# Attention pipeline rework: double-buffered rope output, query scale moved into the exponential, three output slots, reordered Pool and PE periods, FFN scratch placed elsewhere

A Trainium2 kernel in raw Bass, reviewed for correctness before it was run.

## The reference

~~~python
import numpy as np
import jax
import jax.numpy as jnp
def _softmax(x, axis=-1):
    return jax.nn.softmax(x, axis=axis)
def _gelu(x):
    return jax.nn.gelu(x, approximate=True)
def _silu(x):
    return jax.nn.silu(x)
def _sigmoid(x):
    return jax.nn.sigmoid(x)
def _layernorm(x, axis=-1, eps=1e-05):
    m = jnp.mean(x, axis=axis, keepdims=True)
    v = jnp.var(x, axis=axis, keepdims=True)
    return (x - m) / jnp.sqrt(v + eps)
def _scatter_add(tgt, idx, src, axis=0):
    return tgt.at[idx].add(src)
def _segment_sum(src, seg, n):
    return jax.ops.segment_sum(src, seg, n)
kernel_name = 'mk_macaron_d1_jaxref_r8_55cd96'
def setup_inputs(seed: int=0):
    np.random.seed(seed)
    _w = jnp.asarray
    def _L0_attn_setup():
        import jax, jax.numpy as jnp
        import numpy as np
        DIM = 128
        HEADS = 16
        DIM_HEAD = 64
        NUM_FREQS = 16
        INNER = HEADS * DIM_HEAD
        def rotate_half(x):
            x1 = x[..., ::2]
            x2 = x[..., 1::2]
            return jnp.concatenate((-x2, x1), axis=-1)
        def rope_fourier_cache(seq_len, head_dim, num_freqs):
            freqs = 10000.0 ** (-jnp.arange(0, head_dim, 2, dtype=jnp.float32) / head_dim)
            pos = jnp.arange(seq_len, dtype=jnp.float32)[:, None]
            angles = pos * freqs
            sin = jnp.sin(angles)
            cos = jnp.cos(angles)
            sin = jnp.stack([sin, sin], axis=-1).reshape(seq_len, head_dim)
            cos = jnp.stack([cos, cos], axis=-1).reshape(seq_len, head_dim)
            ffreqs = jnp.arange(1, num_freqs + 1, dtype=jnp.float32)
            p = jnp.arange(seq_len, dtype=jnp.float32)[:, None]
            fourier = jnp.concatenate([jnp.sin(p * ffreqs), jnp.cos(p * ffreqs)], axis=-1)
            return (sin, cos, fourier)
        key = jax.random.key(seed)
        ks = jax.random.split(key, 6)
        b, n = (4, 256)
        x = jax.random.normal(ks[0], (b, n, DIM), dtype=jnp.float32)
        w_qkv = jax.random.normal(ks[1], (3 * INNER, DIM), dtype=jnp.float32) * DIM ** (-0.5)
        w_fproj = jax.random.normal(ks[2], (DIM_HEAD, 2 * NUM_FREQS), dtype=jnp.float32) * (2 * NUM_FREQS) ** (-0.5)
        b_fproj = jax.random.normal(ks[3], (DIM_HEAD,), dtype=jnp.float32) * 0.02
        w_out = jax.random.normal(ks[4], (DIM, INNER), dtype=jnp.float32) * INNER ** (-0.5)
        b_out = jax.random.normal(ks[5], (DIM,), dtype=jnp.float32) * 0.02
        return {'x': x, 'w_qkv': w_qkv, 'w_fproj': w_fproj, 'b_fproj': b_fproj, 'w_out': w_out, 'b_out': b_out}
    _L0_attn_in = _L0_attn_setup()
    def _L0_ffn_setup():
        import math
        import jax, jax.numpy as jnp
        import numpy as np
        B, S, H = (4, 256, 128)
        E, K, I = (8, 2, 128)
        NSH = 2
        CF, RSF = (1.25, 1.0)
        key = jax.random.key(seed)
        ks = jax.random.split(key, 8)
        w = lambda k, sh: jax.random.normal(k, sh, dtype=jnp.float32) * 0.02
        return {'hidden_states': jax.random.normal(ks[0], (B, S, H), dtype=jnp.float32), 'gate_w': w(ks[1], (E, H)), 'we_gate': w(ks[2], (E, I, H)), 'we_up': w(ks[3], (E, I, H)), 'we_down': w(ks[4], (E, H, I)), 'ws_gate': w(ks[5], (NSH * I, H)), 'ws_up': w(ks[6], (NSH * I, H)), 'ws_down': w(ks[7], (H, NSH * I))}
    _L0_ffn_in = _L0_ffn_setup()
    _d = {'L0_attn_x': _L0_attn_in['x'], 'L0_attn_w_qkv': _L0_attn_in['w_qkv'], 'L0_attn_w_fproj': _L0_attn_in['w_fproj'], 'L0_attn_b_fproj': _L0_attn_in['b_fproj'], 'L0_attn_w_out': _L0_attn_in['w_out'], 'L0_attn_b_out': _L0_attn_in['b_out'], 'L0_ffn_gate_w': _L0_ffn_in['gate_w'], 'L0_ffn_we_gate': _L0_ffn_in['we_gate'], 'L0_ffn_we_up': _L0_ffn_in['we_up'], 'L0_ffn_we_down': _L0_ffn_in['we_down'], 'L0_ffn_ws_gate': _L0_ffn_in['ws_gate'], 'L0_ffn_ws_up': _L0_ffn_in['ws_up'], 'L0_ffn_ws_down': _L0_ffn_in['ws_down']}
    _x0 = _d['L0_attn_x']
    _d['L0_attn_x'] = jax.random.normal(jax.random.fold_in(jax.random.key(seed), 1), (8, 512, 128), dtype=_x0.dtype)
    del _x0
    return _d
def reference(L0_attn_x, L0_attn_w_qkv, L0_attn_w_fproj, L0_attn_b_fproj, L0_attn_w_out, L0_attn_b_out, L0_ffn_gate_w, L0_ffn_we_gate, L0_ffn_we_up, L0_ffn_we_down, L0_ffn_ws_gate, L0_ffn_ws_up, L0_ffn_ws_down):
    def _L0_attn_ref(x, w_qkv, w_fproj, b_fproj, w_out, b_out):
        import jax, jax.numpy as jnp
        import numpy as np
        DIM = 128
        HEADS = 16
        DIM_HEAD = 64
        NUM_FREQS = 16
        INNER = HEADS * DIM_HEAD
        def rotate_half(x):
            x1 = x[..., ::2]
            x2 = x[..., 1::2]
            return jnp.concatenate((-x2, x1), axis=-1)
        def rope_fourier_cache(seq_len, head_dim, num_freqs):
            freqs = 10000.0 ** (-jnp.arange(0, head_dim, 2, dtype=jnp.float32) / head_dim)
            pos = jnp.arange(seq_len, dtype=jnp.float32)[:, None]
            angles = pos * freqs
            sin = jnp.sin(angles)
            cos = jnp.cos(angles)
            sin = jnp.stack([sin, sin], axis=-1).reshape(seq_len, head_dim)
            cos = jnp.stack([cos, cos], axis=-1).reshape(seq_len, head_dim)
            ffreqs = jnp.arange(1, num_freqs + 1, dtype=jnp.float32)
            p = jnp.arange(seq_len, dtype=jnp.float32)[:, None]
            fourier = jnp.concatenate([jnp.sin(p * ffreqs), jnp.cos(p * ffreqs)], axis=-1)
            return (sin, cos, fourier)
        b, n, _ = x.shape
        scale = DIM_HEAD ** (-0.5)
        qkv = x @ w_qkv.T
        q, k, v = jnp.split(qkv, 3, axis=-1)
        def to_heads(t):
            return t.reshape(b, n, HEADS, DIM_HEAD).transpose(0, 2, 1, 3)
        q, k, v = (to_heads(q), to_heads(k), to_heads(v))
        sin, cos, fourier = rope_fourier_cache(n, DIM_HEAD, NUM_FREQS)
        fenc = fourier @ w_fproj.T + b_fproj
        fenc = fenc[None, None]
        q = q * cos + rotate_half(q) * sin + fenc
        k = k * cos + rotate_half(k) * sin + fenc
        dots = jnp.einsum('bhid,bhjd->bhij', q, k) * scale
        attn = jax.nn.softmax(dots, axis=-1)
        out = jnp.einsum('bhij,bhjd->bhid', attn, v)
        out = out.transpose(0, 2, 1, 3).reshape(b, n, INNER)
        return out @ w_out.T + b_out
    def _L0_ffn_ref(hidden_states, gate_w, we_gate, we_up, we_down, ws_gate, ws_up, ws_down):
        import math
        import jax, jax.numpy as jnp
        import numpy as np
        B, S, H = (4, 256, 128)
        E, K, I = (8, 2, 128)
        NSH = 2
        CF, RSF = (1.25, 1.0)
        orig_shape = hidden_states.shape
        x = hidden_states.reshape(-1, H)
        N = x.shape[0]
        logits = x.astype(jnp.float32) @ gate_w.astype(jnp.float32).T
        scores = jax.nn.softmax(logits, axis=-1)
        topk_w, topk_idx = jax.lax.top_k(scores, K)
        topk_w = topk_w / (topk_w.sum(-1, keepdims=True) + 1e-20) * RSF
        capacity = math.ceil(CF * N * K / E)
        flat = topk_idx.reshape(-1)
        one_hot = jax.nn.one_hot(flat, E, dtype=jnp.int32)
        pos = jnp.cumsum(one_hot, axis=0) - 1
        pos_tok = jnp.take_along_axis(pos, flat[:, None], axis=1)[:, 0]
        keep = (pos_tok < capacity).reshape(N, K)
        topk_w = topk_w * keep.astype(topk_w.dtype)
        comb = jnp.zeros((N, E), jnp.float32).at[jnp.arange(N)[:, None], topk_idx].add(topk_w)
        g = jnp.einsum('nh,eih->nei', x, we_gate)
        u = jnp.einsum('nh,eih->nei', x, we_up)
        eo = jnp.einsum('nei,ehi->neh', jax.nn.silu(g) * u, we_down)
        y = jnp.einsum('neh,ne->nh', eo, comb)
        sh = jax.nn.silu(x @ ws_gate.T) * (x @ ws_up.T) @ ws_down.T
        return (y + sh).reshape(orig_shape)
    x = L0_attn_x
    x = x + 0.5 * _L0_ffn_ref(_layernorm(x, axis=-1), L0_ffn_gate_w, L0_ffn_we_gate, L0_ffn_we_up, L0_ffn_we_down, L0_ffn_ws_gate, L0_ffn_ws_up, L0_ffn_ws_down)
    x = x + _L0_attn_ref(_layernorm(x, axis=-1), L0_attn_w_qkv, L0_attn_w_fproj, L0_attn_b_fproj, L0_attn_w_out, L0_attn_b_out)
    x = x + 0.5 * _L0_ffn_ref(_layernorm(x, axis=-1), L0_ffn_gate_w, L0_ffn_we_gate, L0_ffn_we_up, L0_ffn_we_down, L0_ffn_ws_gate, L0_ffn_ws_up, L0_ffn_ws_down)
    return x
_drawn_inputs = setup_inputs
def setup_inputs(seed=0):
    import zlib
    import numpy as np
    out = dict(_drawn_inputs(seed))
    spreads = {}
    factors = {'L0_attn_b_fproj': 8.0,
     'L0_ffn_gate_w': 8.0,
     'L0_ffn_we_gate': 8.0,
     'L0_ffn_we_up': 8.0,
     'L0_ffn_we_down': 8.0,
     'L0_ffn_ws_gate': 7.103,
     'L0_ffn_ws_up': 7.023,
     'L0_ffn_ws_down': 7.053,
     'L0_attn_b_out': 2.684}
    for name, (base, spread) in spreads.items():
        noise = np.random.default_rng([zlib.crc32(name.encode()), seed]).standard_normal(out[name].shape)
        drawn = base * np.exp(spread * noise) if base else spread * noise
        out[name] = jnp.asarray(drawn.astype(out[name].dtype))
    for name, factor in factors.items():
        out[name] = (out[name] * factor).astype(out[name].dtype)
    return out
~~~

## The kernel before

This version passed the check below.

Parts that the change does not touch are left out, as marked.

~~~python
from contextlib import ExitStack
import concourse.bass as bass
from concourse import mybir
F32 = mybir.dt.float32
F32R = mybir.dt.float32r
BF16 = mybir.dt.bfloat16
I32 = mybir.dt.int32
ALU = mybir.AluOpType
ACT = mybir.ActivationFunctionType
AX = mybir.AxisListType
P = 128
B, T, D = 8, 512, 128
TT = T // P
HEADS, DH = 16, 64
INNER = HEADS * DH
PAIRS = HEADS // 2
NF = 32
E, NSH, TOPK = 8, 2, 2
GROUPS = NSH + E
CAPACITY = -(-5 * B * T * TOPK // (4 * E))
EPS = 1e-5
QSCALE = DH ** -0.5
QK = 2
NH = 5
SETS = 3
SPLIT3 = 3
RSQRT_MAGIC = 0x5F3759DF
NEWTON = 3
ROUTE_STEPS = 21
LN_STAGES = 7 + 3 * NEWTON
LN_STEPS = TT + 7 + 2 + 4 * NEWTON + TT - 1
# ... lines 32 to 42 left out
def macaron(nc, x, w_gate_up, w_down, gate_t, w_qk, w_v, w_out, b_out, fproj, bproj,
            rope, fourier, consts, consts_b, sel, rows, out):
    with ExitStack() as ctx:
        def sb(name, shape, dt=F32):
            return ctx.enter_context(nc.sbuf_tensor(name, shape, dt))
        def sem(name):
            return ctx.enter_context(nc.semaphore(name))
# ... lines 50 to 55 left out
        gate_hi = sb("gate_hi", [P, E], F32R)
        gate_lo = sb("gate_lo", [P, E], F32R)
        qk_hi = sb("qk_hi", [P, PAIRS, QK, P], F32R)
        qk_lo = sb("qk_lo", [P, PAIRS, QK, P], F32R)
        v_hi = sb("v_hi", [P, INNER], F32R)
        v_lo = sb("v_lo", [P, INNER], F32R)
        wo = sb("wo", [P, PAIRS, D])
        bo = sb("bo", [P, D])
        rope_t = sb("rope_t", [P, 2, T])
        fenc = sb("fenc", [P, 2, T])
        ident = sb("ident", [P, P])
        ident_b = sb("ident_b", [P, P], BF16)
        before_b = sb("before_b", [P, P], BF16)
        ones_b = sb("ones_b", [P, P], BF16)
        lower = sb("lower", [P, E, E])
        sel_b = sb("sel_b", [P, E, P], BF16)
        x2_hi = sb("x2_hi", [P, 2, T], F32R)
        x2_lo = sb("x2_lo", [P, 2, T], F32R)
        xn = sb("xn", [P, TT, D])
# ... lines 75 to 78 left out
        rs = sb("rs", [P, TT])
        rsi = sb("rsi", [P, TT], I32)
        nt = sb("nt", [P, 3, TT])
        work = sb("work", [P, 3 * 4096])
        v_all = work[:, 0:4096].rearrange("p (t n) -> p t n", t=TT)
        pt = work[:, 4096:].rearrange("p (g k n) -> p g k n", g=2, k=TT)
        st_qk = work[:, 0:PAIRS * QK * P].rearrange("p (a b n) -> p a b n", a=PAIRS, b=QK)
        st_v = work[:, 4096:4096 + INNER]
        st_gu = work[:, 4096 + INNER:4096 + INNER + 2 * GROUPS * P]
        o_t = sb("o_t", [P, 4, T])
        act_g, prod = o_t[:, 0:2, :], o_t[:, 2:4, :]
        comb_t = sb("comb_t", [P, T], BF16)
        route = sb("route", [P, 8, TT, E])
        rec_all = sb("rec_all", [P, 2, T])
        pairs = rec_all[:, 0].rearrange("p (n m) -> p n m", n=2)
        pair_gt, pair_ge = (pairs[:, n].rearrange("p (t a e) -> p t a e", t=TT, a=E) for n in range(2))
        small = sb("small", [P, 8, TT])
        mask_b = sb("mask_b", [P, TT, E], BF16)
        count_b = sb("count_b", [P, E], BF16)
        count = sb("count", [P, E])
        tile_n = sb("tile_n", [P, E])
        comb3 = sb("comb3", [P, TT, SPLIT3, E], BF16)
        qk_h = sb("qk_h", [P, SETS, QK, T], F32R)
        qk_l = sb("qk_l", [P, SETS, QK, T], F32R)
        hid_hi, hid_lo = qk_h[:, SETS - 1], qk_l[:, SETS - 1]
        turn = sb("turn", [P, QK, T])
        side = sb("side", [P, QK, T])
        side_turned = sb("side_turned", [P, QK, T])
        neg_max = sb("neg_max", [P, 2, P])
        own_rows = sb("own_rows", [P, TT])
        shift = sb("shift", [P, 2, T], F32R)
        ones_r = sb("ones_r", [P, P], F32R)
        ones_f = sb("ones_f", [P, 32])
        o_raw = sb("o_raw", [P, 2, T])
        den_rows = sb("den_rows", [P, T])
        den_c = sb("den_c", [P, 2, 2, TT])
        den_sum = sb("den_sum", [P, 2, TT])
        rec_c = sb("rec_c", [P, 2, 2, TT])
        den_d = nc.dram_tensor("den_d", (B * PAIRS, 4, T), F32).ap()
        rec_d = nc.dram_tensor("rec_d", (B * PAIRS, 2, T), F32).ap()
        st_down = work[:, 4096 + INNER + 2 * GROUPS * P:4096 + INNER + 3 * GROUPS * P]
        free = 4096 + INNER + 3 * GROUPS * P
        fourier_s, fproj_s = work[0:NF, free:free + T], work[0:NF, free + T:free + T + P]
        bproj_s = sb("bproj_s", [P, 1])
        banks = ctx.enter_context(nc.psum_tensor("banks", [P, 8, T], F32))
        bank = [banks[:, i, :] for i in range(8)]
# ... lines 125 to 132 left out
        def setup_sync(sp):
# ... lines 134 to 138 left out
            sp.dma_start(fproj_s, fproj).then_inc(in_fourier, 16)
            sp.dma_start(bproj_s[:], bproj).then_inc(in_fourier, 16)
            sp.dma_start(lower[:].rearrange("p a b -> p (a b)"), consts[1][:, 0:E * E]).then_inc(in_small, 16)
            sp.dma_start(st_down, w_down).then_inc(in_ffn, 16)
# ... lines 143 to 145 left out
            for b in range(1, B):
                sp.dma_start(x_tok[:, b], x[b].rearrange("(t p) d -> p t d", p=P)).then_inc(in_x, 16)
            sp.dma_start(work[:, 0:PAIRS * QK * P], w_qk).then_inc(in_att, 16)
            sp.dma_start(st_v, w_v).then_inc(in_att, 16)
            sp.dma_start(wo[:].rearrange("p g d -> p (g d)"), w_out).then_inc(in_att, 16)
            sp.dma_start(rope_t[:].rearrange("p a t -> p (a t)"), rope).then_inc(in_att, 16)
            sp.dma_start(bo[:], b_out).then_inc(in_att, 16)
            sp.dma_start(own_rows[:], rows).then_inc(in_att, 16)
        def setup_act(act):
            act.wait_ge(in_first, 32)
            nc.scalar.activation(gate_hi[:], gate_w[:], ACT.Copy).then_inc(w_hi_ready, 1)
            act.wait_ge(in_fourier, 48)
            act.wait_ge(fenc_ps, 1)
            nc.scalar.activation(fenc[:, 1, :], bank[6][:], ACT.Identity, bias=bproj_s[:, 0:1]).then_inc(fenc_ready, 1)
            act.wait_ge(fenc_ready, 1)
            nc.scalar.activation(fenc[:, 0, :], fenc[:, 1, :], ACT.Copy, scale=QSCALE).then_inc(fenc_ready, 1)
        def ffn_weights_high(act):
            act.wait_ge(in_ffn, 32)
            nc.scalar.activation(gu_hi[:].rearrange("p g n -> p (g n)"), st_gu, ACT.Copy).then_inc(w_hi_ready, 1)
            nc.scalar.activation(down_hi[:].rearrange("p g n -> p (g n)"), st_down, ACT.Copy).then_inc(w_hi_ready, 1)
        def setup_dve(dve):
            nc.vector.memset(ones_b[:], 1.0).then_inc(consts_ready, 1)
            nc.vector.memset(comb_t[:], 0.0).then_inc(consts_ready, 1)
            nc.vector.memset(neg_max[:], 0.0).then_inc(consts_ready, 1)
            nc.vector.memset(ones_f[:], 1.0).then_inc(consts_ready, 1)
            nc.vector.memset(ones_r[:].bitcast(F32), 1.0).then_inc(consts_ready, 1)
        def gate_low(dve):
            dve.wait_ge(w_hi_ready, 1)
            nc.vector.tensor_tensor(gate_lo[:], gate_w[:], gate_hi[:], ALU.subtract).then_inc(w_lo_ready, 1)
        def gate_up_low(dve):
            dve.wait_ge(w_hi_ready, 2)
            nc.vector.tensor_tensor(gu_lo[:].rearrange("p g n -> p (g n)"), st_gu,
                                    gu_hi[:].rearrange("p g n -> p (g n)"), ALU.subtract).then_inc(w_lo_ready, 1)
        def down_low(dve):
            dve.wait_ge(w_hi_ready, 3)
            nc.vector.tensor_tensor(down_lo[:].rearrange("p g n -> p (g n)"), st_down,
                                    down_hi[:].rearrange("p g n -> p (g n)"), ALU.subtract).then_inc(w_lo_ready, 1)
        def setup_pe(pe):
            pe.wait_ge(in_fourier, 48)
            nc.tensor.matmul(bank[6][:], fproj_s, fourier_s, start=True, stop=True).then_inc(fenc_ps, 1)
        def norm_stage(steps, n, xb):
            even, odd = stats[:, :, 0:3], stats[:, :, 3:6]
# ... lines 188 to 225 left out
        def ffn(tag, last, follow=None):
# ... lines 227 to 231 left out
            G, U, C = (bank[0], bank[1]), (bank[2], bank[3]), (bank[4], bank[5])
            Y, M = bank[6], bank[7]
            YT = C[1]
# ... lines 235 to 239 left out
            LAG_Y = 4
            OPEN = 4
            NORM_EARLY_AT = {5: range(0, 1), 6: range(1, 4), 7: range(4, 7), 8: range(7, 9), 9: range(9, 11)}
            NORM_AT = {0: range(11, 13), 1: range(13, 15), 2: range(15, 16)}
            NORM_FIRST_AT = {0: range(0, 4), 1: range(4, 10), 2: range(10, 16)}
            ROUTE_EARLY_AT = {6: range(0, 2), 7: range(2, 5), 8: range(5, 6), 9: range(6, 8)}
            ROUTE_AT = {0: range(8, 14), 1: range(14, 20)}
            FRONT_AT, GATE_AT, LOGITS_AT, EXP_AT, POSITIONS_AT, COMBINE_AT = 4, 6, 6, 7, 2, 3
# ... lines 248 to 268 left out
            def pe(pe):
# ... lines 270 to 285 left out
                def gate_up(b, k, before, more):
                    if k == 0:
                        pe.wait_ge(s["x_lo_ready"], b + 1)
                    for dst, j, read, done in ((G[k % 2], 0, "silu", "gate_ps"),
# ... lines 290 to 294 left out
                        for n, (w, a) in enumerate(((gu_hi, x2_hi), (gu_lo, x2_hi), (gu_hi, x2_lo))):
                            ins = nc.tensor.matmul(dst[:], w[:, j + k, :], of_batch(a, b),
                                                   start=(n == 0), stop=(n == 2))
                        ins.then_inc(s[done], 1)
                def positions(b):
                    pe.wait_ge(s["masks"], b + 1)
# ... lines 301 to 325 left out
                def project(b, k, before):
# ... lines 327 to 329 left out
                    for n, (w, a) in enumerate(((down_hi, hid_hi), (down_lo, hid_hi), (down_hi, hid_lo))):
                        ins = nc.tensor.matmul(Y[:], w[:, k, :], a[:, k % 2, :], start=(k == 0 and n == 0),
                                               stop=(k == GROUPS - 1 and n == 2))
                    ins.then_inc(s["y_ps"], 1)
                def transpose_y(b):
                    pe.wait_ge(s["y_copied"], b)
# ... lines 336 to 350 left out
                def step(b, k, before, more):
                    gate_up(b, k, before, more)
                    if k == LAG_Y - 1 and not before:
                        pe.wait_ge(w_lo_ready, 3)
                    if k == COMBINE_AT:
                        combine_t(b)
# ... lines 357 to 373 left out
                front(0)
                pe.wait_ge(w_lo_ready, 1)
                gate(0)
                turn_logits(0)
                pe.wait_ge(in_small, 16 * 4)
                pe.wait_ge(consts_ready, 5)
                pe.wait_ge(w_lo_ready, 2)
                pe.wait_ge(fenc_ready, 1)
                groups(pe, step, end)
            def act(act):
                def x_high(b):
                    act.wait_ge(s["xt_ps"], b + 1)
                    nc.scalar.activation(xh(b), M[:], ACT.Copy).then_inc(s["x_hi_ready"], 1)
                def copy_logits(b):
                    act.wait_ge(s["logits_t"], b + 1)
                    nc.scalar.activation(log_t, M[:], ACT.Copy).then_inc(s["logits_copied"], 1)
                def exponentials(b):
                    act.wait_ge(s["shifted"], b + 1)
                    nc.scalar.activation(route[:, 1], route[:, 0], ACT.Exp).then_inc(s["exps"], 1)
                def silu(b, k, before):
                    act.wait_ge(s["gate_ps"], group(b, k + 1))
                    if before or k >= 2:
                        act.wait_ge(s["gated"], group(b, k - 1))
                    nc.scalar.activation(act_g[:, k % 2, :], G[k % 2][:], ACT.Silu).then_inc(s["silu"], 1)
                def hidden_high(b, k, before):
                    if k < NSH:
# ... lines 400 to 402 left out
                    if before or k >= 2:
                        act.wait_ge(s["y_ps"], group(b, k - 1))
                    nc.scalar.activation(hid_hi[:, k % 2, :], hid[:, k % NH, :], ACT.Copy)\
                      .then_inc(s["hid_hi_ready"], 1)
                def copy_y(b):
                    act.wait_ge(s["y_ps"], b * GROUPS)
                    nc.scalar.activation(y_f, Y[:], ACT.Copy, scale=0.5).then_inc(s["y_copied"], 1)
                def step(b, k, before, more):
                    silu(b, k, before)
# ... lines 412 to 437 left out
            def dve(dve):
# ... lines 439 to 442 left out
                def x_low(b):
                    dve.wait_ge(s["x_hi_ready"], b + 1)
                    nc.vector.tensor_tensor(xl(b), M[:], xh(b),
                                            ALU.subtract).then_inc(s["x_lo_ready"], 1)
                def route_stage(n, b):
                    tt, ts = nc.vector.tensor_tensor, nc.vector.tensor_scalar
# ... lines 449 to 452 left out
                    elif n == 1:
                        tt(big(0), logits, per_e(small_t(0)), ALU.subtract).then_inc(s["shifted"], 1)
                    elif n == 2:
                        dve.wait_ge(s["exps"], b + 1)
# ... lines 457 to 500 left out
                    else:
                        tt(comb3[:, :, 2, :], big(7), comb3[:, :, 1, :], ALU.subtract).then_inc(s["comb_parts"], 1)
                def combine_ready(b, before):
                    dve.wait_ge(s["comb_ps"], b + 1)
# ... lines 505 to 507 left out
                def gated(b, k, before):
# ... lines 509 to 518 left out
                    nc.vector.tensor_tensor(dst, act_g[:, k % 2, :], U[k % 2][:],
                                            ALU.mult).then_inc(s["gated"], 1)
                def weighted(b, k):
                    dve.wait_ge(s["weight_ps"], b * E + (k - NSH + 1))
# ... lines 523 to 525 left out
                    nc.vector.tensor_tensor(hid[:, k % NH, :], prod[:, k % 2, :], C[k % 2][:],
                                            ALU.mult).then_inc(s["hidden"], 1)
                def residual(b):
                    dve.wait_ge(s["yt_ps"], b)
# ... lines 530 to 579 left out
                dve.wait_ge(in_small, 16 * 4)
                dve.wait_ge(w_lo_ready, 2)
                for k in (7, 8, 9):
                    norm_and_route((), 1, ROUTE_EARLY_AT[k], 0)
# ... lines 584 to 596 left out
                end(B)
            def pool(pool):
                def hidden_low(b, k, before):
                    pool.wait_ge(s["hid_hi_ready"], group(b, k + 1))
                    if before or k >= 2:
                        pool.wait_ge(s["y_ps"], group(b, k - 1))
                    nc.gpsimd.tensor_tensor(hid_lo[:, k % 2, :], hid[:, k % NH, :], hid_hi[:, k % 2, :],
                                            ALU.subtract).then_inc(s["hid_lo_ready"], 1)
                after_attention(pool)
                for k in range(2):
# ... lines 607 to 623 left out
        def attention():
# ... lines 625 to 631 left out
            S = [banks[:, 2 * i:2 * i + 2, :] for i in range(2)]
            M2 = banks[:, 4:6, :]
            O, J = bank[6], bank[7]
            OWN = (slice(0, DH), slice(DH, P))
            Q, K = 0, 1
            N = B * PAIRS
            YS = N // 2
            W_ALL = 3 + PAIRS + 2
            FILL_AT = 5
            EARLY_FRONT, EARLY_K, EARLY_Q = 5, 7, 8
            PERIODS = range(-3, N + 4)
            NORM_U = (3, 5, 6, 7)
            def at_least(eng, sem_, n):
                if n > 0:
                    eng.wait_ge(sem_, n)
            def exists(g):
                return 0 <= g < N
            def value_tile(p):
                n = p + 3
                return (n // (2 * TT), n // TT % 2, n % TT) if 0 <= n < B * 2 * TT else None
            def ys_before(p):
                return min(max((p - 3) // 2, 0), YS)
            def y_at(p):
                return (p - 4) // 2 if p % 2 == 0 and 0 <= p - 4 < N else None
            def front_at(p):
                return (p + 4) // PAIRS if (p + 4) % PAIRS == 0 and 1 <= (p + 4) // PAIRS < B else None
            def qk_high(act, b):
                act.wait_ge(in_att, 16 * 6)
                pair = bass.ds(b, 1)
                nc.scalar.activation(qk_hi[:, pair, K], st_qk[:, pair, K], ACT.Copy)
                nc.scalar.activation(qk_hi[:, pair, Q], st_qk[:, pair, Q], ACT.Copy,
                                     scale=QSCALE).then_inc(w_hi_ready, 1)
            def qk_low(dve, b):
                dve.wait_ge(w_hi_ready, b + 4)
                pair = bass.ds(b, 1)
                nc.vector.tensor_tensor(qk_lo[:, pair, K], st_qk[:, pair, K], qk_hi[:, pair, K], ALU.subtract)
                nc.vector.scalar_tensor_tensor(qk_lo[:, pair, Q], st_qk[:, pair, Q], QSCALE,
                                               qk_hi[:, pair, Q], ALU.mult, ALU.subtract).then_inc(w_lo_ready, 1)
            def early_pe(pe, k):
                if k == EARLY_FRONT:
                    pe.wait_ge(ffn1["xn_ready"], B + 1)
                    front(0)
                if k == EARLY_K:
                    pe.wait_ge(w_lo_ready, 4)
                    pe.wait_ge(s["x_lo_ready"], 1)
                    project(0, K).then_inc(s["k_ps"], 1)
                if k == EARLY_Q:
                    pe.wait_ge(s["k_roped"], 1)
                    project(0, Q).then_inc(s["q_ps"], 1)
            def early_act(act, k):
                if k in (FILL_AT + 1, FILL_AT + 2):
                    cols = slice((k - FILL_AT - 1) * T, (k - FILL_AT) * T)
                    nc.scalar.activation(v_hi[:, cols], st_v[:, cols], ACT.Copy).then_inc(w_hi_ready, 1)
                if k == EARLY_FRONT:
                    act.wait_ge(s["xt_ps"], 1)
                    nc.scalar.activation(x2_hi[:, 0], J, ACT.Copy).then_inc(s["x_hi_ready"], 1)
            def early_dve(dve, k):
                if k in (FILL_AT + 1, FILL_AT + 2):
                    cols = slice((k - FILL_AT - 1) * T, (k - FILL_AT) * T)
                    dve.wait_ge(w_hi_ready, 3 + PAIRS + k - FILL_AT)
                    nc.vector.tensor_tensor(v_lo[:, cols], st_v[:, cols], v_hi[:, cols],
                                            ALU.subtract).then_inc(w_lo_ready, 1)
                if k == EARLY_FRONT:
                    x_low(dve, 0)
# ... lines 696 to 699 left out
            def front(b):
                for t in range(TT):
                    ins = nc.tensor.transpose(J[:, t * P:(t + 1) * P], xn[:, t, :], ident[:])
                ins.then_inc(s["xt_ps"], 1)
            def project(g, part):
                x = g // PAIRS % 2
                for n, (w, a) in enumerate(((qk_hi, x2_hi), (qk_lo, x2_hi), (qk_hi, x2_lo))):
                    ins = nc.tensor.matmul(J, w[:, g % PAIRS, part, :], a[:, x], start=(n == 0), stop=(n == 2))
                return ins
            def x_low(dve, b):
                dve.wait_ge(s["x_hi_ready"], b + 1)
                nc.vector.tensor_tensor(x2_lo[:, b % 2], J, x2_hi[:, b % 2],
                                        ALU.subtract).then_inc(s["x_lo_ready"], 1)
            def rope(dve, g, part, projected, done):
                dve.wait_ge(projected, g + 1)
                at_least(dve, s["low"], g)
                nc.vector.tensor_tensor(turn[:, part], J, rope_t[:, 0, :], ALU.mult)
                nc.vector.tensor_tensor(side[:, part], J, rope_t[:, 1, :], ALU.mult).then_inc(done, 1)
            def pe(pe):
                def values(p):
                    b, half, t = value_tile(p)
                    cols, tok = slice(half * T, (half + 1) * T), slice(t * P, (t + 1) * P)
                    if p == PERIODS[0]:
                        pe.wait_ge(w_lo_ready, W_ALL)
                    pe.wait_ge(s["x_lo_ready"], b + 1)
                    pe.wait_ge(s["q_roped"], min(max(p + 3, 1), N))
                    at_least(pe, s["v_ready"], p + 3)
                    at_least(pe, s["shift_ready"], min(p + 1, N))
                    for n, (a, w) in enumerate(((x2_hi, v_hi), (x2_lo, v_hi), (x2_hi, v_lo))):
                        ins = nc.tensor.matmul(J, a[:, b % 2, tok], w[:, cols], start=(n == 0), stop=(n == 2))
                    ins.then_inc(s["v_ps"], 1)
                def maxima(g, qt):
                    if qt == 0:
                        pe.wait_ge(s["k_high"], g + 1)
                        pe.wait_ge(s["q_high"], g + 1)
                    at_least(pe, s["maxes"], g * TT + qt)
                    for h in range(2):
# ... lines 737 to 739 left out
                def turn_maxima(g, p):
# ... lines 741 to 743 left out
                    pe.wait_ge(s["q_roped"], min(p + 3, N))
                    nc.tensor.transpose(J[:, 0:P], neg_max[:, g % 2, :], ident[:]).then_inc(s["shift_ps"], 1)
                def scores(g, kt):
                    n = g * TT + kt
                    if kt == 0:
                        pe.wait_ge(s["low"], g + 1)
                    at_least(pe, s["probs"], n - 1)
                    keys = slice(kt * P, (kt + 1) * P)
# ... lines 752 to 761 left out
                def apply_v(g, kt):
                    if kt == 0:
                        pe.wait_ge(s["probs"], (g + 1) * TT)
                        pe.wait_ge(s["v_ready"], min(g + TT, B * 2 * TT) if g % PAIRS else g + TT)
                        at_least(pe, s["den_copied"], g)
# ... lines 767 to 773 left out
                def denominators(g):
                    pe.wait_ge(s["o_copied"], g + 1)
                    for kt in range(TT):
                        for h in range(2):
                            c = 32 * (2 * h + kt % 2)
                            ins = nc.tensor.matmul(O[c:c + 32, :], ones_f[:], pt[:, g % 2, kt, h * T:(h + 1) * T],
                                                   start=(kt < 2), stop=(kt >= 2))
                    ins.then_inc(s["den_ps"], 1)
                def project_out(i, p):
                    pe.wait_ge(s["o_ready"], 2 * i + 2)
                    pe.wait_ge(s["den_copied"], min(p, N))
                    at_least(pe, s["y_done"], i)
                    for t in range(TT):
                        for a in range(2):
                            g = 2 * i + a
                            ins = nc.tensor.matmul(O[:, t * P:(t + 1) * P], o_t[:, g % 4, t * P:(t + 1) * P],
                                                   wo[:, g % PAIRS, :], start=(a == 0), stop=(a == 1))
                    ins.then_inc(s["y_ps"], 1)
                def period(p):
                    new, nxt, last = p + 2, p + 1, p - 1
                    if exists(p):
                        scores(p, 0)
                    if exists(new) and new > 0:
                        pe.wait_ge(s["x_lo_ready"], new // PAIRS + 1)
                        pe.wait_ge(s["v_ready"], p + 3)
                        at_least(pe, s["shift_ready"], p + 1)
                        project(new, K).then_inc(s["k_ps"], 1)
                    if exists(last):
                        apply_v(last, 0)
                    if exists(new) and new > 0:
                        pe.wait_ge(s["k_roped"], new + 1)
                        project(new, Q).then_inc(s["q_ps"], 1)
                    if exists(nxt):
                        if nxt == 0:
                            pe.wait_ge(ffn1["x_done"], B)
                        maxima(nxt, 0)
                    if exists(p):
                        scores(p, 1)
                    if exists(last):
                        apply_v(last, 1)
                    if exists(nxt):
                        maxima(nxt, 1)
                    if exists(last):
                        apply_v(last, 2)
                        apply_v(last, 3)
                    if exists(p):
                        scores(p, 2)
                    if exists(nxt):
                        maxima(nxt, 2)
                    if value_tile(p):
                        values(p)
                    if exists(last):
                        denominators(last)
                    if exists(p):
                        scores(p, 3)
                    if exists(nxt):
                        maxima(nxt, 3)
                    if front_at(p) is not None:
                        pe.wait_ge(s["xn_ready"], front_at(p))
                        pe.wait_ge(s["v_ready"], p + 4)
                        front(front_at(p))
                    if y_at(p) is not None:
                        project_out(y_at(p), p)
                    if exists(nxt):
                        turn_maxima(nxt, p)
                for p in PERIODS:
                    period(p)
            def act(act):
                def x_high(b):
                    act.wait_ge(s["xt_ps"], b + 1)
                    nc.scalar.activation(x2_hi[:, b % 2], J, ACT.Copy).then_inc(s["x_hi_ready"], 1)
                def values(p):
                    b, half, t = value_tile(p)
                    act.wait_ge(s["v_ps"], p + 4)
                    at_least(act, s["o_ps"], (b - 1) * PAIRS + (half + 1) * TT)
                    nc.scalar.activation(v_all[:, t, half * T:(half + 1) * T], J, ACT.Copy).then_inc(s["v_ready"], 1)
                def exponentials(g, kt):
                    act.wait_ge(s["scores"], g * TT + kt + 1)
                    if kt == 0:
                        at_least(act, s["den_ps"], g - 1)
                    nc.scalar.activation(pt[:, g % 2, kt, :], S[kt % 2].rearrange("p h q -> p (h q)"),
                                         ACT.Exp).then_inc(s["probs"], 1)
                def high(g, part, summed, done):
                    act.wait_ge(summed, g + 1)
                    nc.scalar.activation(qk_h[:, g % SETS, part], turn[:, part], ACT.Copy).then_inc(done, 1)
                def copy_o(g):
                    act.wait_ge(s["o_ps"], g + 1)
                    at_least(act, s["o_ready"], g - 1)
                    nc.scalar.activation(o_raw[:, g % 2], O, ACT.Copy).then_inc(s["o_copied"], 1)
                def copy_den(g):
                    act.wait_ge(s["den_ps"], g + 1)
                    at_least(act, s["den_out"], 16 * g)
                    nc.scalar.activation(den_rows[:], O, ACT.Copy).then_inc(s["den_copied"], 1)
                def period(p):
                    new, nxt, last = p + 2, p + 1, p - 1
                    if exists(p):
                        exponentials(p, 0)
# ... lines 871 to 889 left out
            def dve(dve):
                def maxima(g, qt):
                    dve.wait_ge(s["max_ps"], g * TT + qt + 1)
                    if qt == 0:
# ... lines 894 to 896 left out
                def spread_maxima(g):
                    dve.wait_ge(s["shift_ps"], g + 1)
                    at_least(dve, s["scores"], (g - 1) * TT)
                    nc.vector.tensor_tensor(shift[:, g % 2, :].rearrange("p (t q) -> p t q", t=TT),
                                            J[:, 0:P].unsqueeze(1).broadcast_to([P, TT, P]),
                                            own_rows[:].unsqueeze(2).broadcast_to([P, TT, P]),
                                            ALU.mult).then_inc(s["shift_ready"], 1)
                def reciprocals(g):
                    dve.wait_ge(s["den_in"], 16 * (g + 1))
# ... lines 906 to 910 left out
                def residual(i):
                    b = 2 * i // PAIRS
                    dve.wait_ge(s["y_ps"], i + 1)
                    dve.wait_ge(s["bias_added"], b + 1)
                    xb = x_tok[:, b].rearrange("p t d -> p (t d)")
# ... lines 916 to 924 left out
                def period(p):
# ... lines 926 to 942 left out
                    norm(p, 7)
                    if exists(nxt):
                        maxima(nxt, 3)
                    if front_at(p) is not None:
                        x_low(dve, front_at(p))
                    if exists(nxt):
                        spread_maxima(nxt)
                assert len(NORM_U) * TT == LN_STAGES
                dve.wait_ge(ffn1["x_done"], B)
                for p in PERIODS:
                    period(p)
            def pool(pool):
                def fourier_part(g, part, roped, n):
                    pool.wait_ge(roped, g + 1)
                    nc.gpsimd.tensor_tensor(turn[:, part], turn[:, part], fenc[:, part, :],
                                            ALU.add).then_inc(s["with_fourier"], 1)
                def turned_part(g, part, done, n):
                    pool.wait_ge(s["turned"], 64 * (g + 1))
                    pool.wait_ge(s["with_fourier"], 2 * g + n)
                    nc.gpsimd.tensor_tensor(turn[:, part], turn[:, part], side_turned[:, part],
                                            ALU.add).then_inc(done, 1)
                def low(g, part, high):
                    pool.wait_ge(high, g + 1)
                    return nc.gpsimd.tensor_tensor(qk_l[:, g % SETS, part], turn[:, part], qk_h[:, g % SETS, part],
                                                   ALU.subtract)
                def normalise(g):
                    pool.wait_ge(rec_in[g % 2], 32 * (g // 2 + 1))
                    pool.wait_ge(s["o_copied"], g + 1)
                    at_least(pool, s["y_ps"], (g - 4) // 2 + 1)
                    nc.gpsimd.tensor_tensor(o_t[:, g % 4], o_raw[:, g % 2], rec_all[:, g % 2],
                                            ALU.mult).then_inc(s["o_ready"], 1)
                def bias(b):
                    if b:
                        pool.wait_ge(s["xn_ready"], b)
                    nc.gpsimd.tensor_tensor(x_tok[:, b], x_tok[:, b], bo[:].unsqueeze(1).broadcast_to([P, TT, D]),
                                            ALU.add).then_inc(s["bias_added"], 1)
                def period(p):
                    new = p + 2
                    if exists(p) and p % PAIRS == 1:
                        bias(p // PAIRS)
                    if exists(new):
                        fourier_part(new, K, s["k_roped"], 1)
                        fourier_part(new, Q, s["q_roped"], 2)
                        turned_part(new, K, s["k_sum"], 1)
                        turned_part(new, Q, s["q_sum"], 2)
                    if exists(p - 2):
                        normalise(p - 2)
                    if exists(new):
                        low(new, K, s["k_high"])
                        low(new, Q, s["q_high"]).then_inc(s["low"], 1)
                pool.wait_ge(fenc_ready, 2)
                pool.wait_ge(ffn1["x_done"], B)
                for p in PERIODS:
                    period(p)
            def sync(sp):
                half = DH // 2
                def turn_partitions(g):
                    sp.wait_ge(s["k_roped"], g + 1)
                    sp.wait_ge(s["q_roped"], g + 1)
                    for h in range(2):
                        for a in range(2):
                            first = h * DH + a * half
                            sp.dma_start(side_turned[first:first + half],
                                         side[h * DH + 1 - a:(h + 1) * DH:2]).then_inc(s["turned"], 16)
                def reciprocals_out(g):
                    sp.wait_ge(s["rec_ready"], g + 1)
                    sp.dma_start(rec_d[g].rearrange("h (p c) -> p h c", p=P), rec_c[:, g % 2]).then_inc(s["rec_out"], 16)
                def reciprocals_in(g):
                    sp.wait_ge(s["rec_out"], 16 * (g + 1))
                    at_least(sp, s["o_ready"], g - 1)
                    for h in range(2):
                        sp.dma_start(rec_all[h * DH:(h + 1) * DH, g % 2],
                                     rec_d[g, h:h + 1].broadcast_to([DH, T])).then_inc(rec_in[g % 2], 16)
                def den_in(g):
# ... lines 1017 to 1060 left out
        @block.gpsimd
        def _(pool):
            ffn1["gpsimd"](pool)
            att["gpsimd"](pool)
            ffn2["gpsimd"](pool)
def kernel(L0_attn_x, L0_attn_w_qkv, L0_attn_w_fproj, L0_attn_b_fproj, L0_attn_w_out, L0_attn_b_out,
# ... lines 1067 to 1122 left out
    for name, v in arrays.items():
        v = np.ascontiguousarray(v)
        inputs[f"in_{name}"] = v
        args.append(nc.dram_tensor(f"in_{name}", v.shape, mybir.dt.from_np(v.dtype), kind="ExternalInput").ap())
    out = nc.dram_tensor("out", (B, T, D), F32, kind="ExternalOutput").ap()
# ... lines 1128 to 1131 left out
~~~

## The change

The change gives `turn` two slots so that the rope of one head pair can start before the low parts of the previous pair are finished. It moves the `low` and `normalise` work on Pool to points where their inputs are already there. The space comes from one shared `fenc`, possible because `QSCALE` is now applied inside the exponential, and from cutting `o_t` to three slots with `prod` laid over `side_turned`. PE issues the last maxima of the next pair before the denominators, so that DVE gets them sooner.

~~~diff
--- before.py
+++ after.py
@@ -61,9 +61,9 @@
         v_lo = sb("v_lo", [P, INNER], F32R)
         wo = sb("wo", [P, PAIRS, D])
         bo = sb("bo", [P, D])
         rope_t = sb("rope_t", [P, 2, T])
-        fenc = sb("fenc", [P, 2, T])
+        fenc = sb("fenc", [P, T])
         ident = sb("ident", [P, P])
         ident_b = sb("ident_b", [P, P], BF16)
         before_b = sb("before_b", [P, P], BF16)
         ones_b = sb("ones_b", [P, P], BF16)
@@ -84,10 +84,9 @@
         pt = work[:, 4096:].rearrange("p (g k n) -> p g k n", g=2, k=TT)
         st_qk = work[:, 0:PAIRS * QK * P].rearrange("p (a b n) -> p a b n", a=PAIRS, b=QK)
         st_v = work[:, 4096:4096 + INNER]
         st_gu = work[:, 4096 + INNER:4096 + INNER + 2 * GROUPS * P]
-        o_t = sb("o_t", [P, 4, T])
-        act_g, prod = o_t[:, 0:2, :], o_t[:, 2:4, :]
+        o_t = sb("o_t", [P, 3, T])
         comb_t = sb("comb_t", [P, T], BF16)
         route = sb("route", [P, 8, TT, E])
         rec_all = sb("rec_all", [P, 2, T])
         pairs = rec_all[:, 0].rearrange("p (n m) -> p n m", n=2)
@@ -100,11 +99,12 @@
         comb3 = sb("comb3", [P, TT, SPLIT3, E], BF16)
         qk_h = sb("qk_h", [P, SETS, QK, T], F32R)
         qk_l = sb("qk_l", [P, SETS, QK, T], F32R)
         hid_hi, hid_lo = qk_h[:, SETS - 1], qk_l[:, SETS - 1]
-        turn = sb("turn", [P, QK, T])
+        turn = sb("turn", [P, 2, QK, T])
         side = sb("side", [P, QK, T])
         side_turned = sb("side_turned", [P, QK, T])
+        act_g, prod = o_t[:, 0:2, :], side_turned
         neg_max = sb("neg_max", [P, 2, P])
         own_rows = sb("own_rows", [P, TT])
         shift = sb("shift", [P, 2, T], F32R)
         ones_r = sb("ones_r", [P, P], F32R)
@@ -155,11 +155,9 @@
             act.wait_ge(in_first, 32)
             nc.scalar.activation(gate_hi[:], gate_w[:], ACT.Copy).then_inc(w_hi_ready, 1)
             act.wait_ge(in_fourier, 48)
             act.wait_ge(fenc_ps, 1)
-            nc.scalar.activation(fenc[:, 1, :], bank[6][:], ACT.Identity, bias=bproj_s[:, 0:1]).then_inc(fenc_ready, 1)
-            act.wait_ge(fenc_ready, 1)
-            nc.scalar.activation(fenc[:, 0, :], fenc[:, 1, :], ACT.Copy, scale=QSCALE).then_inc(fenc_ready, 1)
+            nc.scalar.activation(fenc[:], bank[6][:], ACT.Identity, bias=bproj_s[:, 0:1]).then_inc(fenc_ready, 1)
         def ffn_weights_high(act):
             act.wait_ge(in_ffn, 32)
             nc.scalar.activation(gu_hi[:].rearrange("p g n -> p (g n)"), st_gu, ACT.Copy).then_inc(w_hi_ready, 1)
             nc.scalar.activation(down_hi[:].rearrange("p g n -> p (g n)"), st_down, ACT.Copy).then_inc(w_hi_ready, 1)
@@ -657,17 +655,14 @@
                 return (p + 4) // PAIRS if (p + 4) % PAIRS == 0 and 1 <= (p + 4) // PAIRS < B else None
             def qk_high(act, b):
                 act.wait_ge(in_att, 16 * 6)
                 pair = bass.ds(b, 1)
-                nc.scalar.activation(qk_hi[:, pair, K], st_qk[:, pair, K], ACT.Copy)
-                nc.scalar.activation(qk_hi[:, pair, Q], st_qk[:, pair, Q], ACT.Copy,
-                                     scale=QSCALE).then_inc(w_hi_ready, 1)
+                nc.scalar.activation(qk_hi[:, pair], st_qk[:, pair], ACT.Copy).then_inc(w_hi_ready, 1)
             def qk_low(dve, b):
                 dve.wait_ge(w_hi_ready, b + 4)
                 pair = bass.ds(b, 1)
-                nc.vector.tensor_tensor(qk_lo[:, pair, K], st_qk[:, pair, K], qk_hi[:, pair, K], ALU.subtract)
-                nc.vector.scalar_tensor_tensor(qk_lo[:, pair, Q], st_qk[:, pair, Q], QSCALE,
-                                               qk_hi[:, pair, Q], ALU.mult, ALU.subtract).then_inc(w_lo_ready, 1)
+                nc.vector.tensor_tensor(qk_lo[:, pair], st_qk[:, pair], qk_hi[:, pair],
+                                        ALU.subtract).then_inc(w_lo_ready, 1)
             def early_pe(pe, k):
                 if k == EARLY_FRONT:
                     pe.wait_ge(ffn1["xn_ready"], B + 1)
                     front(0)
@@ -711,10 +706,11 @@
                 nc.vector.tensor_tensor(x2_lo[:, b % 2], J, x2_hi[:, b % 2],
                                         ALU.subtract).then_inc(s["x_lo_ready"], 1)
             def rope(dve, g, part, projected, done):
                 dve.wait_ge(projected, g + 1)
-                at_least(dve, s["low"], g)
-                nc.vector.tensor_tensor(turn[:, part], J, rope_t[:, 0, :], ALU.mult)
+                at_least(dve, s["low"], g - 1)
+                at_least(dve, s["turned"], 64 * g)
+                nc.vector.tensor_tensor(turn[:, g % 2, part], J, rope_t[:, 0, :], ALU.mult)
                 nc.vector.tensor_tensor(side[:, part], J, rope_t[:, 1, :], ALU.mult).then_inc(done, 1)
             def pe(pe):
                 def values(p):
                     b, half, t = value_tile(p)
@@ -785,9 +781,9 @@
                     at_least(pe, s["y_done"], i)
                     for t in range(TT):
                         for a in range(2):
                             g = 2 * i + a
-                            ins = nc.tensor.matmul(O[:, t * P:(t + 1) * P], o_t[:, g % 4, t * P:(t + 1) * P],
+                            ins = nc.tensor.matmul(O[:, t * P:(t + 1) * P], o_t[:, g % 3, t * P:(t + 1) * P],
                                                    wo[:, g % PAIRS, :], start=(a == 0), stop=(a == 1))
                     ins.then_inc(s["y_ps"], 1)
                 def period(p):
                     new, nxt, last = p + 2, p + 1, p - 1
@@ -821,14 +817,14 @@
                     if exists(nxt):
                         maxima(nxt, 2)
                     if value_tile(p):
                         values(p)
+                    if exists(nxt):
+                        maxima(nxt, 3)
                     if exists(last):
                         denominators(last)
                     if exists(p):
                         scores(p, 3)
-                    if exists(nxt):
-                        maxima(nxt, 3)
                     if front_at(p) is not None:
                         pe.wait_ge(s["xn_ready"], front_at(p))
                         pe.wait_ge(s["v_ready"], p + 4)
                         front(front_at(p))
@@ -851,12 +847,12 @@
                     act.wait_ge(s["scores"], g * TT + kt + 1)
                     if kt == 0:
                         at_least(act, s["den_ps"], g - 1)
                     nc.scalar.activation(pt[:, g % 2, kt, :], S[kt % 2].rearrange("p h q -> p (h q)"),
-                                         ACT.Exp).then_inc(s["probs"], 1)
+                                         ACT.Exp, scale=QSCALE).then_inc(s["probs"], 1)
                 def high(g, part, summed, done):
                     act.wait_ge(summed, g + 1)
-                    nc.scalar.activation(qk_h[:, g % SETS, part], turn[:, part], ACT.Copy).then_inc(done, 1)
+                    nc.scalar.activation(qk_h[:, g % SETS, part], turn[:, g % 2, part], ACT.Copy).then_inc(done, 1)
                 def copy_o(g):
                     act.wait_ge(s["o_ps"], g + 1)
                     at_least(act, s["o_ready"], g - 1)
                     nc.scalar.activation(o_raw[:, g % 2], O, ACT.Copy).then_inc(s["o_copied"], 1)
@@ -953,53 +949,54 @@
                     period(p)
             def pool(pool):
                 def fourier_part(g, part, roped, n):
                     pool.wait_ge(roped, g + 1)
-                    nc.gpsimd.tensor_tensor(turn[:, part], turn[:, part], fenc[:, part, :],
+                    nc.gpsimd.tensor_tensor(turn[:, g % 2, part], turn[:, g % 2, part], fenc[:],
                                             ALU.add).then_inc(s["with_fourier"], 1)
                 def turned_part(g, part, done, n):
                     pool.wait_ge(s["turned"], 64 * (g + 1))
                     pool.wait_ge(s["with_fourier"], 2 * g + n)
-                    nc.gpsimd.tensor_tensor(turn[:, part], turn[:, part], side_turned[:, part],
+                    nc.gpsimd.tensor_tensor(turn[:, g % 2, part], turn[:, g % 2, part], side_turned[:, part],
                                             ALU.add).then_inc(done, 1)
                 def low(g, part, high):
                     pool.wait_ge(high, g + 1)
-                    return nc.gpsimd.tensor_tensor(qk_l[:, g % SETS, part], turn[:, part], qk_h[:, g % SETS, part],
+                    return nc.gpsimd.tensor_tensor(qk_l[:, g % SETS, part], turn[:, g % 2, part], qk_h[:, g % SETS, part],
                                                    ALU.subtract)
                 def normalise(g):
                     pool.wait_ge(rec_in[g % 2], 32 * (g // 2 + 1))
                     pool.wait_ge(s["o_copied"], g + 1)
-                    at_least(pool, s["y_ps"], (g - 4) // 2 + 1)
-                    nc.gpsimd.tensor_tensor(o_t[:, g % 4], o_raw[:, g % 2], rec_all[:, g % 2],
+                    at_least(pool, s["y_ps"], (g - 3) // 2 + 1)
+                    nc.gpsimd.tensor_tensor(o_t[:, g % 3], o_raw[:, g % 2], rec_all[:, g % 2],
                                             ALU.mult).then_inc(s["o_ready"], 1)
                 def bias(b):
                     if b:
                         pool.wait_ge(s["xn_ready"], b)
                     nc.gpsimd.tensor_tensor(x_tok[:, b], x_tok[:, b], bo[:].unsqueeze(1).broadcast_to([P, TT, D]),
                                             ALU.add).then_inc(s["bias_added"], 1)
                 def period(p):
-                    new = p + 2
+                    new, nxt = p + 2, p + 1
                     if exists(p) and p % PAIRS == 1:
                         bias(p // PAIRS)
+                    if exists(nxt):
+                        low(nxt, K, s["k_high"])
+                        low(nxt, Q, s["q_high"]).then_inc(s["low"], 1)
+                    if exists(p - 3):
+                        normalise(p - 3)
                     if exists(new):
                         fourier_part(new, K, s["k_roped"], 1)
                         fourier_part(new, Q, s["q_roped"], 2)
                         turned_part(new, K, s["k_sum"], 1)
                         turned_part(new, Q, s["q_sum"], 2)
-                    if exists(p - 2):
-                        normalise(p - 2)
-                    if exists(new):
-                        low(new, K, s["k_high"])
-                        low(new, Q, s["q_high"]).then_inc(s["low"], 1)
-                pool.wait_ge(fenc_ready, 2)
+                pool.wait_ge(fenc_ready, 1)
                 pool.wait_ge(ffn1["x_done"], B)
                 for p in PERIODS:
                     period(p)
             def sync(sp):
                 half = DH // 2
                 def turn_partitions(g):
                     sp.wait_ge(s["k_roped"], g + 1)
                     sp.wait_ge(s["q_roped"], g + 1)
+                    at_least(sp, s["q_sum"], g)
                     for h in range(2):
                         for a in range(2):
                             first = h * DH + a * half
                             sp.dma_start(side_turned[first:first + half],
~~~

## The check

The check is the build for the chip, then a run in the instruction-level simulator with its race detector on. The run must end, and the outputs must be finite and agree with the reference within bounds. The ways it can end:

A. it passes
B. a data race: two accesses to the same memory (SBUF, PSUM or DRAM) that nothing orders, a PSUM bank conflict among them
C. a semaphore race: a wait that different increments can meet, or an increment or clear that is not ordered with a wait and can change what the wait sees
D. deadlock or hang: instructions wait on each other for ever, whether the build finds the cycle, the simulator stops, or the run times out
E. NaN or inf turns up in an output or on the way
F. wrong values: finite, but they differ from the reference by more than the check allows
G. a read of memory that was never written or still holds another tile's data, or an access out of bounds
H. the build refuses the kernel: no space, an operand or instruction that the hardware rules do not allow, or a check of the builder such as low-precision accumulation
I. the chip stops the program with an error

## The review, before the run

**1. `prod` over `side_turned` (least trusted).**
- FFN users: DVE writes `prod[:, k % 2]` in `gated` and reads it in `weighted`, for every k from 2 to 9 of every batch.
- Attention users: four DMAs per pair write `side_turned` in `turn_partitions`, and Pool reads it in `turned_part`.

Attention starts inside ffn1. `EARLY_FRONT, EARLY_K, EARLY_Q = 5, 7, 8` are group numbers of the last batch. The count `3 + PAIRS + k - FILL_AT` in `early_dve` confirms this, because it follows the eighth `qk_high`. `period` projects only `new > 0`, so pair 0 must be projected and roped by these hooks.

`q_roped` therefore reaches 1 around DVE step 8. Group 9 must still run `gated`, which writes `prod[:, 1]`, and `weighted`, which reads it.

For g = 0, `turn_partitions` waits for `k_roped >= 1` and `q_roped >= 1`. The new line `at_least(sp, s["q_sum"], g)` waits for nothing at g = 0. The DMAs may then write all of `side_turned` while group 9 uses it.

Pool and DVE wait for `ffn1["x_done"]` before their periods, and PE waits before `maxima(0, 0)`. None of these holds the sync queue. The old `prod` in `o_t[:, 2:4]` was safe because `o_t` is first written by `normalise`, behind Pool's wait. An `x_done` wait in the undisplayed part of `sync` would order this. The old layout gave no reason for one, and the diff adds none.

**2. `turn`, two slots.** `rope(g)` overwrites the slot of g-2 after `low >= g-1`, meaning low(g-2) is done. That low itself waited for ACT's `high`. Safe.

**3. `side` and `side_turned` within attention.** `turned >= 64*g` ends the DMA reads of `side` for g-1. `q_sum >= g` ends Pool's reads of `side_turned`; the K read is earlier on the same in-order queue. Four DMAs of 16 give 64 per pair, and pair g+1 cannot be issued before pair g has landed. Safe.

**4. `o_t`, three slots.** normalise(g) replaces g-3, which is read by project_out((g-3)//2), and waits for `(g-3)//2 + 1`. For g = 3, 4, 5 this is 1, 1, 2, as needed. project_out at p needs `o_ready >= p-2`, and normalise(p-3) runs in Pool period p. At p = 66 it needs 64, and normalise(63) is in period 66. Safe.

**5. Pool order.** low(p+1) needs ACT's high from the period before. scores(p, 0) needs low(p), done in Pool period p-1. `copy_o(p-1)` needs normalise(p-3), which depends on no PE work of period p. No cycle found.

**6. PE order.** `maxima(nxt, 3)` now waits for DVE's `maxima(nxt, 2)` before `denominators(last)`. It would hang only if DVE took `reciprocals(last)` before that. The old normalise(p-2) points to reciprocals one period later. M2 is banks 4 and 5 and O is bank 6, so there is no new bank sharing.

**7. Semaphore counts.** `qk_high` and `qk_low` still give one increment per call. `fenc_ready` now ends at 1, and the visible waits ask for 1.

**8. Numerics and shapes.** `QSCALE` is 1/8, a power of two, so scaling scores and shift in the exponential is equivalent. `fenc` is unscaled for both parts, consistently with unscaled Q weights. `prod` has two rows of T either way. The bytes balance: 2 KiB from `fenc` and 2 KiB from `o_t` pay for 4 KiB of `turn`.

**9. Start of ffn2.** Its first writes to `prod` follow attention's last residual on DVE. That residual depends on `y_ps`, `o_ready` and the earlier `turned_part`. Safe.

Chances: A 23%, B 64%, C 1%, D 7%, E 1%, F 2%, G 1%, H 1%, I 0%.
Forecast: B.

## The result

The version failed with a data race.

~~~text
RaceCondition: Single-core race (core 0)
WRITE(side_turned) without proper synchronization with prior op READ(side_turned) which is DVE instruction #644, but this WRITE is only synchronized with DVE instructions through #642. The current op is SDMA packets on HWDGE queue of SP (qSPDynamicHW) engines 0,1,2,3,4,5,6,7,8,9,10,11,12,13,14,15 (#25 on engine 0).
Prior Instruction I-3691 : DVE TensorTensor wait:S[f1_hid_lo_ready]>=74 out=[dt.float32@work_set+6656:[[12288, 128], [1, 512]]] in=[dt.float32@side_turned_set:[[1024, 128], [1, 512]], dt.float32@banks_set+2048:[[4096, 128], [1, 512]]] op=AluOpType.mult  update:S[f1_hidden]++1
Current Instruction I-79 :  SP DMACopy wait:S[att_q_roped]>=1 out=[dt.float32@side_turned_set:[[1024, 32], [1, 1024]]] in=[dt.float32@side_set+1024:[[2048, 32], [1, 1024]]] queue=qSPDynamicHW mode=Copy oob_is_err=True cce_op=AluOpType.bypass single_packet=False ant_dge_precooked=False  update:S[att_turned]+=16
~~~

## The repair

A later version passed the same check. Against the failing version:

~~~diff
--- before.py
+++ after.py
@@ -97,19 +97,19 @@
         count = sb("count", [P, E])
         tile_n = sb("tile_n", [P, E])
         comb3 = sb("comb3", [P, TT, SPLIT3, E], BF16)
         qk_h = sb("qk_h", [P, SETS, QK, T], F32R)
         qk_l = sb("qk_l", [P, SETS, QK, T], F32R)
         hid_hi, hid_lo = qk_h[:, SETS - 1], qk_l[:, SETS - 1]
         turn = sb("turn", [P, 2, QK, T])
         side = sb("side", [P, QK, T])
         side_turned = sb("side_turned", [P, QK, T])
-        act_g, prod = o_t[:, 0:2, :], side_turned
+        act_g, prod = o_t[:, 0:2, :], turn[:, 1]
         neg_max = sb("neg_max", [P, 2, P])
         own_rows = sb("own_rows", [P, TT])
         shift = sb("shift", [P, 2, T], F32R)
         ones_r = sb("ones_r", [P, P], F32R)
         ones_f = sb("ones_f", [P, 32])
         o_raw = sb("o_raw", [P, 2, T])
         den_rows = sb("den_rows", [P, T])
         den_c = sb("den_c", [P, 2, 2, TT])
         den_sum = sb("den_sum", [P, 2, TT])
~~~

## Why

**The fault.** The change cuts `o_t` to three slots and moves the FFN scratch with `act_g, prod = o_t[:, 0:2, :], side_turned`. `prod` is written and read by DVE up to the last group of ffn1. `side_turned` is written by the sync queue's DMAs in `turn_partitions`, and the first of these are not held until ffn1 ends.

**The read named by the tool.** The prior instruction is a DVE multiply over `side_turned_set` at offset 0 and `banks_set+2048`. One bank is 512 floats, so 2048 is bank 4, which is `C[0]`. This is the multiply in `weighted`, `prod[:, k % 2, :], C[k % 2][:]`, with k even.

Its wait is `f1_hid_lo_ready >= 74`. `hid` has `NH = 5` slots. If the wait is for the slot's previous user, the multiply belongs to group 78 counted from 0, since 78 - 5 + 1 = 74. That is k = 8 of batch 7, the last batch. The wait line itself is left out, so the trip is an inference; the even k is not.

**The write named by the tool.** The current instruction is an SP copy from `side_set+1024` with 32 rows in steps of two, waiting on `att_q_roped >= 1`. That is the copy of g = 0, h = 0, a = 0: it reads from partition 1 of `side` and writes partitions 0 to 31. Each row covers 1024 floats, so both halves of `prod` are hit.

**Why nothing orders them.** `EARLY_FRONT, EARLY_K, EARLY_Q = 5, 7, 8` place the start of pair 0 inside ffn1's last batch. The copies wait for `k_roped` and `q_roped` to reach 1. The added `at_least(sp, s["q_sum"], g)` is empty at g = 0. The tool says that the write follows DVE only through #642, while the read is #644. The rope increment therefore says nothing about the later `weighted`. The `x_done` waits of DVE and Pool stand before their attention periods and do not hold this copy.

In the version before, `prod` was `o_t[:, 2:4, :]`. In attention, `o_t` is written only by `normalise`, which Pool reaches after `pool.wait_ge(ffn1["x_done"], B)`.

**The repair.** Its single line sets `prod` to `turn[:, 1]`. Slot 1 of `turn` belongs to odd pairs. The early hooks serve pair 0, which uses slot 0; PE periods project `new > 0`, and DVE ropes those pairs in its own periods. In attention, slot 1 is first written by `rope` of pair 1, on DVE itself, after `dve.wait_ge(ffn1["x_done"], B)`. Pool's work on it also follows Pool's `x_done` wait, and ACT's `high` waits for Pool's sum.

At the other end, pair 63 is the last user of slot 1. Its `low` on Pool comes before `normalise(63)`, which the last projection and residual need before ffn2 writes `prod`. The shapes agree: `[P, QK, T]` with QK = 2.

This cures the fault, because the early copy and ffn1 no longer share bytes. Slot 0 would not do: `rope` of pair 0 writes it inside ffn1. A wait of the sync queue for `x_done` before its first copy should also order the two, at the price of the early start (not run).

**Not involved.** The shared `fenc`, the scale in the exponential, the three `o_t` slots as attention uses them, the two `turn` slots, and the new orders in PE and Pool all stay in the passing version.

**Not settled.** Which DVE instructions #642 and #643 are is not shown. Nor is it shown whether later groups would also have been reported.

## On a chip

Harm is possible on a chip: the copy can replace `prod` before `weighted` reads it, which gives wrong hidden values, and a later `gated` could write over the turned data of pair 0. The Trainium skill's page "Trainium Architecture — The Big Picture" says that engines run in parallel and that unsynchronised access to the same memory is a real hazard. How often the timing would go wrong is not shown. The Trainium skill's page "DMA: Bandwidth & Descriptors" gives about 0.6 microseconds to the first byte for a copy issued from Sync, which may let the reported read win; that orders nothing, and a later group can still collide.

## The review in hindsight

The review named the fault and the letter. The deciding step was to ask which attention work starts inside ffn1, and then to put g = 0 into the new wait: "The new line `at_least(sp, s["q_sum"], g)` waits for nothing at g = 0." It then checked that the `x_done` waits of Pool, DVE and PE do not hold the sync queue, and why the old place in `o_t` had been safe.

One omission is real but small. It named group 9 and `prod[:, 1]`, a collision that the run neither confirms nor refutes. The reported read is of `prod[:, 0]` with bank 4, so it belongs to an even group, by count group 8. The review said "around DVE step 8", yet did not consider that group 8's own `weighted` could still follow the rope in DVE's order. The displayed code leaves out that order, so only the possibility could have been listed.

## What to carry to other kernels

When scratch of one phase is laid over a buffer of the next, list every writer of that buffer, DMA queues included, and find each one's first write. If the next phase starts some work early, put the first trip's index into its waits: a wait for a count of zero orders nothing. A semaphore raised in the middle of an engine's program says nothing about that engine's later instructions, so check that each queue's first use of the overlay in the next phase is ordered after the scratch's last use. Check the other end as well, where the scratch comes back into use after that phase.
